# A change to a kernel

A Trainium2 kernel in raw Bass. Each change is traced through the code before it is run; then its result is given, and at the end why.

## The inputs

From the reference program:

~~~python
kernel_name = 'mk_perceiver_d1_seqx_r4_5efe26'
~~~

The reference program's inputs, by name, type and shape:

~~~text
x: float32 [1, 256, 512]
ctx_2048: float32 [1, 4096, 512]
mask_BxS2_bk0: bool [1, 4096]
L0_attn_w_qkv: float32 [512, 1536]
L0_attn_w_out: float32 [512, 512]
L0_attn_q_gain: float32 [16]
L0_ffn_gate_w: float32 [512, 64]
L0_ffn_gate_proj_w: float32 [64, 512, 192]
L0_ffn_up_proj_w: float32 [64, 512, 192]
L0_ffn_down_proj_w: float32 [64, 192, 512]
~~~

## The kernel

This version passes the check below. Parts that the changes do not touch are left out, as marked.

~~~python
import numpy as np
import concourse.bass as bass
from concourse import mybir
from contextlib import ExitStack
F32 = mybir.dt.float32
BF16 = mybir.dt.bfloat16
F32R = mybir.dt.float32r
I32 = mybir.dt.int32
U8 = mybir.dt.uint8
ALU = mybir.AluOpType
ACT = mybir.ActivationFunctionType
AX = mybir.AxisListType
P = 128
TOK, D = 256, 512
TH = TOK // P
DC = D // P
MEM = 4096
GRP = 512
NG = MEM // GRP
KC = GRP // P
HEADS, HD = 16, 32
HG = 4
EXP_N, TOPK, INTER = 64, 8, 192
TEAM = 4
TEAMS = EXP_N // TEAM
BLK = P // TEAM
RING = 4
LAPS = TEAMS // RING
EARLY = 3
FIXED = EARLY * TEAM
LATE = TEAMS - EARLY
AHEAD = 20000
MAIN_I = P
TAIL_I = INTER - MAIN_I
EPS_LN, EPS_UNIT = 1e-5, 1e-6
XSCALE = float(1.0 / np.sqrt(np.float32(D)))
BIG = 1e30
LOWEST = -3.0e38
def perceiver(nc, x, ctxm, mask, w_qkv, w_out, q_gain, gate_w, gate_proj, up_proj, down_proj,
              rope_cs, out):
    es = ExitStack()
    with es:
        def sb(name, shape, dt=F32):
            return es.enter_context(nc.sbuf_tensor(name, shape, dt))
        def sem(name):
            return es.enter_context(nc.semaphore(name))
        psum = es.enter_context(nc.psum_tensor("psum", [P, 8, 512], F32))
        bank = [psum[:, i, :] for i in range(8)]
        ident = sb("ident", [P, P])
        ident_b = sb("ident_b", [P, P], BF16)
        causal_b = sb("causal_b", [P, 3, P], BF16)
        order_row = sb("order_row", [EXP_N, EXP_N])
        order_col = sb("order_col", [EXP_N, 1])
        turn_row = sb("turn_row", [EXP_N, EXP_N])
        slot_no = sb("slot_no", [P, TOK // BLK, BLK])
        ones_b = sb("ones_b", [P, P], BF16)
        ones_f = sb("ones_f", [P, HD])
        later_b = sb("later_b", [P, TH, TOK], BF16)
        col_i = sb("col_i", [P, 1])
        row8 = sb("row8", [NG, NG])
        x_sb = sb("x_sb", [P, TH, D])
        xn = sb("xn", [P, TH, D])
        xnT = sb("xnT", [P, DC, TOK])
        stats = sb("stats", [P, TH, 6])
        meanvar = sb("meanvar", [P, TH, 2])
        rstd = sb("rstd", [P, TH])
        var_eps = sb("var_eps", [P, TH])
        root_t = sb("root_t", [P, TH])
        mask_u8 = sb("mask_u8", [NG, GRP], U8)
        bias8 = sb("bias8", [NG, GRP])
# ... lines 71 to 76 left out
        after = sb("after", [NG, 1])
        before = sb("before", [NG, 1])
        plan = sb("plan", [1, 16], I32)
        any_valid = sb("any_valid", [P, 1])
        GU_W = DC * INTER
        DOWN_AT = 2 * GU_W
        TAIL_AT = DOWN_AT + D
        SLOT_W = TAIL_AT + D // 2
        TEAM_W = TEAM * SLOT_W
# ... lines 86 to 88 left out
            def carve(shape, dt=F32):
                n = int(np.prod(shape[1:])) * (4 if dt == F32 else 2) // 4
                assert pos[0] + n <= end, (pos, n, end)
                a = store[:, pos[0]:pos[0] + n]
                pos[0] += n
                if dt != F32:
                    a = a.bitcast(dt)
                names = "abcd"[:len(shape) - 1]
                if len(names) > 1:
                    a = a.rearrange(f"p ({' '.join(names)}) -> p {' '.join(names)}",
                                    **{k: v for k, v in zip(names[:-1], shape[1:])})
                return a
            return carve
        ring = [store[:, r * TEAM_W:(r + 1) * TEAM_W].rearrange("p (e n) -> p e n", e=TEAM) for r in range(RING)]
        LAST = EARLY * TEAM_W
        END = RING * TEAM_W + 7168
# ... lines 105 to 160 left out
        a_scale = sb("a_scale", [P, TH])
        place_T = sb("place_T", [P, TOK], F32R)
        y_parts = sb("y_parts", [P, 2, D], F32R)
        w_slot = sb("w_slot", [P, 1])
        cs_sb = sb("cs_sb", [P, TH, 2, HD // 2])
        gain_sb = sb("gain_sb", [P, HEADS])
        gate_sb = sb("gate_sb", [P, DC, EXP_N])
        head_ss = sb("head_ss", [P, TH, 2 * HEADS])
        head_r = sb("head_r", [P, TH, 2 * HEADS])
        head_t = sb("head_t", [P, TH, 2 * HEADS])
        q_neg = sb("q_neg", [P, TH, HEADS])
        s_max = sb("s_max", [P, 2, TH * 4])
        s_nmax = sb("s_nmax", [P, 2, TH * 4])
        logits = sb("logits", [P, TH, EXP_N])
        top8 = sb("top8", [P, TH, 8])
        cut = sb("cut", [P, TH, EXP_N])
        ntop = sb("ntop", [P, TH])
        rsum = sb("rsum", [P, TH])
        turns = sb("turns", [1, EXP_N], I32)
        cnt_i = sb("cnt_i", [1, TEAMS], I32)
        rounds = sb("rounds", [1, TEAMS], I32)
        s_x = sem("x_loaded")
        s_mask = sem("mask_loaded")
        s_const = sem("constants_ready")
        s_gpc = sem("gpsimd_chain")
        s_dve = sem("dve_chain")
        s_dvl = sem("dve_loop_chain")
        s_flag = sem("flags_ready")
        s_pos = sem("positions_ready")
        s_pick = sem("pick_ready")
        s_list = sem("list_in_psum")
        s_plan = sem("plan_ready")
        s_xn = sem("normed_ready")
        s_xnt = sem("normedT_in_psum")
        s_xna = sem("normedT_copied_act")
        s_xnd = sem("normedT_copied_dve")
# ... lines 197 to 233 left out
        s_pv = sem("self_values_in_psum")
        s_yn = sem("heads_normed")
        s_op = sem("projection_in_psum")
        s_x2 = sem("x2_ready")
        s_lg = sem("logits_in_psum")
        s_tv = sem("top_values_ready")
        s_ex = sem("router_exp_ready")
        s_ch = sem("chosen_ready")
        s_rw = sem("router_weights_ready")
        s_rank = sem("ranks_in_psum")
        s_num = sem("sizes_in_psum")
        s_flp = sem("tables_flipped_in_psum")
        s_flc = sem("tables_flipped")
        s_tnp = sem("tables_in_turn_order_in_psum")
        s_tn = sem("tables_in_turn_order")
        s_pk0 = sem("first_pick_written")
        s_xp1 = sem("first_parts_ready")
        s_xr1 = sem("first_rest_ready")
        s_xp2 = sem("second_parts_ready")
        s_xp = sem("third_parts_ready")
        s_trn = sem("turn_table_ready")
        s_lst = sem("turn_lists_in_psum")
        s_cnt = sem("turns_and_rounds_ready")
        s_rk = sem("rank_table_ready")
        s_ap = sem("rank_less_slot_ready")
        s_pk = sem("pick_written")
        s_mx = sem("mix_written")
        s_mtp = sem("mixT_in_psum")
        s_mt = sem("mixT_ready")
        s_xg = sem("gathered_in_psum")
        s_xgc = sem("gathered_ready")
        s_w = [sem(f"weights_loaded_{r}") for r in range(RING)]
        s_gu = sem("gate_up_in_psum")
        s_si = sem("silu_ready")
        s_h = sem("hidden_ready")
        s_htp = sem("hiddenT_in_psum")
        s_ht = sem("hiddenT_ready")
        s_y = sem("expert_out_in_psum")
        s_ws = sem("slot_weight_ready")
        s_yh = sem("weighted_out_first_part")
# ... lines 274 to 277 left out
        y_half = (psum[:, 6, D // 2:], psum[:, 7, 0:D // 2])
        y_whole = psum[:, 6:8, :].rearrange("p b n -> p (b n)")[:, D // 2:D // 2 + D]
        QK_BANKS = (6, 7, 0, 1)
        PT_BANKS = (6, 7, 0)
        class Chain:
            def __init__(self, eng, s, base=0):
                self.eng, self.s, self.base, self.n = eng, s, base, 0
            def step(self, ins, wait=True):
                self.n += 1
                ins.then_inc(self.s, 1)
                if wait:
                    self.wait()
            def wait(self):
                self.eng.wait_ge(self.s, self.base + self.n)
        ctx_rows = ctxm[0].rearrange("(g c p) d -> g p c d", g=NG, p=P)
        @block.sync
        def _(sp):
            sp.dma_start(mask_u8[:, :], mask[0].rearrange("(g n) -> g n", g=NG)).then_inc(s_mask, 16)
            sp.dma_start(x_sb[:, :, :], x[0].rearrange("(h p) d -> p h d", p=P)).then_inc(s_x, 16)
            sp.wait_ge(s_plan, 1)
            n = sp.value_load(plan[0:1, 15:16], min_val=1, max_val=NG // 2)
            with sp.Fori(0, n) as i:
                pair = [sp.value_load(plan[0:1, bass.ds(i * 2 + j, 1)], min_val=0, max_val=NG - 1) for j in range(2)]
                sp.wait_ge(s_o, 2 * i + 2)
                for j, g in enumerate(pair):
                    sp.dma_start(ctx[:, j], ctx_rows[g]).then_inc(s_ctx[j], 16)
            sp.dma_start(wqkv_sb, w_qkv.rearrange("(p c) n -> p c n", c=DC)).then_inc(s_wq, 16)
            sp.dma_start(wout_sb, w_out.rearrange("(c p) n -> p c n", c=DC)).then_inc(s_wo, 16)
            sp.dma_start(gate_sb[:, :, :], gate_w.rearrange("(p c) n -> p c n", c=DC)).then_inc(s_gw, 16)
            def team_of(q):
                return [sp.value_load(turns[0:1, bass.ds(q * TEAM + j, 1)], min_val=0, max_val=EXP_N - 1) for j in range(TEAM)]
            def load_team(team, r):
                for j, e in enumerate(team):
                    lane = ring[r][:, j]
                    for dst, src in ((lane[:, 0:GU_W], gate_proj[bass.ds(e, 1)].rearrange("e (p c) n -> p (e c n)", c=DC)),
                                     (lane[:, GU_W:DOWN_AT], up_proj[bass.ds(e, 1)].rearrange("e (p c) n -> p (e c n)", c=DC)),
                                     (lane[:, DOWN_AT:TAIL_AT], down_proj[bass.ds(e, 1), 0:MAIN_I].rearrange("e r n -> (e r) n")),
                                     (lane[0:TAIL_I, TAIL_AT:SLOT_W], down_proj[bass.ds(e, 1), MAIN_I:, 0:D // 2].rearrange("e r n -> (e r) n")),
                                     (lane[TAIL_I:, TAIL_AT:SLOT_W], down_proj[bass.ds(e, 1), MAIN_I:, D // 2:].rearrange("e r n -> (e r) n"))):
                        sp.dma_start(dst, src).then_inc(s_w[r], 16)
            for r in range(EARLY - 1):
                load_team(range(r * TEAM, (r + 1) * TEAM), r)
            sp.wait_ge(s_x1, 2)
            load_team(range((EARLY - 1) * TEAM, EARLY * TEAM), EARLY - 1)
            sp.wait_ge(s_op, 2)
            sp.wait_ge(s_cnt, 2)
            load_team(team_of(EARLY), EARLY)
            done = sp.alloc_register("sp_done")
            sp.reg_mov(done, 0)
            def reload(q, r):
                count = sp.value_load(rounds[0:1, bass.ds(q - RING, 1)], min_val=1, max_val=TOK // BLK)
                sp.reg_add(done, done, count)
                team = team_of(q)
                sp.wait_ge(s_y, sp.snap(done))
                load_team(team, r)
            with sp.Fori(1, LAPS) as lap:
                for r in range(RING):
                    reload(lap * RING + r, r)
            for h in range(TH):
                sp.wait_ge(s_fin, h + 1)
                sp.dma_start(out[0, h * P:(h + 1) * P, :], x_sb[:, h]).then_inc(s_out, 16)
            sp.wait_ge(s_out, 32)
        def inverse_root(dve, ch, y, v, t):
            yi, vi = y.bitcast(I32), v.bitcast(I32)
            ch.step(dve.tensor_scalar(yi, vi, 1, None, ALU.logical_shift_right))
            ch.step(dve.tensor_scalar(yi, yi, -1.0, float(0x5F3759DF), ALU.mult, ALU.add))
            for _ in range(3):
                ch.step(dve.tensor_tensor(t, y, y, ALU.mult))
                ch.step(dve.scalar_tensor_tensor(t, t, -0.5, v, ALU.mult, ALU.mult))
                ch.step(dve.scalar_tensor_tensor(y, t, 1.5, y, ALU.add, ALU.mult))
        def rotate(eng, ch, h, src, dst, parts):
            cos = cs_sb[:, h, 0, :].unsqueeze(1).to_broadcast([P, HEADS // 2, HD // 2])
            sin = cs_sb[:, h, 1, :].unsqueeze(1).to_broadcast([P, HEADS // 2, HD // 2])
            pairs, out = (t.rearrange("p (a d) -> p a d", d=2 * HD) for t in (src, dst))
            t1, t2 = pairs[:, :, 0:HD // 2], pairs[:, :, HD // 2:HD]
            bits = [parts[:, n].rearrange("p (a d) -> p a d", d=HD // 2) for n in range(4)]
            for bit, t, f in zip(bits, (t1, t2, t1, t2), (cos, sin, sin, cos)):
                ch.step(eng.tensor_tensor(bit, t, f, ALU.mult), wait=False)
            ch.wait()
            ch.step(eng.tensor_tensor(out[:, :, 0:HD // 2], bits[0], bits[1], ALU.subtract), wait=False)
            return eng.tensor_tensor(out[:, :, HD // 2:HD], bits[2], bits[3], ALU.add)
        def half_norm(dve, ch, h):
# ... lines 360 to 371 left out
        def transpose_half(pe, b, h):
            for c in range(DC):
                last = pe.transpose(bank[b][:, c * P:(c + 1) * P], xn[:, h, c::DC], ident[:, :])
            last.then_inc(s_xnt, 1)
        def half_of_xnT(h):
            return xnT[:, :, h * P:(h + 1) * P]
        def chunks(b):
            return bank[b].rearrange("p (c t) -> p c t", c=DC)
        @block.gpsimd
        def _(pool):
            ch = Chain(pool, s_gpc)
            ch.step(pool.memset(ident[:, :], 0.0), wait=False)
            ch.step(pool.memset(ones_b[:, :], 1.0), wait=False)
            ch.step(pool.memset(ident_b[:, :], 0.0), wait=False)
            ch.step(pool.memset(causal_b[:, :, :], 0.0), wait=False)
            ch.step(pool.memset(later_b[:, :, :], 1.0), wait=True)
            pool.affine_select(out=ident[:, :], in_=ident[:, :], compare_op=ALU.not_equal, fill=1.0,
                               base=0, pattern=[[-1, P]], channel_multiplier=1).then_inc(s_const, 1)
            pool.affine_select(out=later_b[:, :, :], in_=later_b[:, :, :], compare_op=ALU.is_gt, fill=0.0,
                               base=0, pattern=[[-P, TH], [1, TOK]], channel_multiplier=-1).then_inc(s_const, 1)
            pool.iota(col_i[:, :], pattern=[[0, 1]], base=0, channel_multiplier=1,
                      allow_small_or_imprecise_dtypes=True).then_inc(s_const, 1)
# ... lines 394 to 435 left out
            pool.wait_ge(s_rw, 1)
            pool.wait_ge(s_cnt, 2)
            step = pool.alloc_register("pool_step")
            pool.reg_mov(step, 0)
            def rounds_of(q, table):
                count = pool.value_load(rounds[0:1, bass.ds(q, 1)], min_val=1, max_val=TOK // BLK)
                cols = bass.ds(q * TEAM, TEAM)
                def over_slots(t):
                    return t[:, :, cols].unsqueeze(3).to_broadcast([P, TH, TEAM, BLK])
                with pool.Fori(0, count) as r:
                    v = pool.snap(step)
                    slots = slot_no[:, bass.ds(r, 1), :].unsqueeze(1).to_broadcast([P, TH, TEAM, BLK])
                    pool.wait_ge(s_pk, v + 1)
                    pool.tensor_tensor(apart, over_slots(table[:, 1]), slots, ALU.subtract).then_inc(s_ap, 1)
                    pool.wait_ge(s_pk, v + 2)
                    pool.wait_ge(s_mtp, v + 1)
                    pool.tensor_tensor(mix_t, pick_t, over_slots(table[:, 0]), ALU.mult).then_inc(s_mx, 1)
                    pool.reg_add(step, step, 1)
            with pool.Fori(0, EARLY) as q:
                rounds_of(q, rw_rank)
            pool.wait_ge(s_tn, 1)
            with pool.Fori(EARLY, TEAMS) as q:
                rounds_of(q, turned)
            pool.wait_ge(s_pk, pool.snap(step) + 1)
            pool.tensor_tensor(apart, apart, apart, ALU.subtract).then_inc(s_ap, 1)
        @block.vector
        def _(dve):
            ch = Chain(dve, s_dve)
            dve.memset(place_T[:, :].bitcast(F32), 0.0).then_inc(s_mt, 1)
            dve.memset(y_parts[:, :, :].bitcast(F32), 0.0).then_inc(s_yl, 1)
            for h in range(TH):
                dve.memset(bank[4 + 2 * h], 0.0).then_inc(s_o, 1)
            ch.step(dve.memset(o_acc, 0.0), wait=False)
            ch.step(dve.memset(alpha[:, :], 0.0), wait=False)
            ch.step(dve.memset(l_run[:, :], 0.0), wait=False)
            ch.step(dve.memset(m_run[:, :], LOWEST), wait=False)
            dve.wait_ge(s_const, 4)
            ch.step(dve.tensor_copy(col_b[:, :], col_i[0:EXP_N, :]), wait=False)
            dve.wait_ge(s_mask, 16)
            dve.tensor_reduce(flag_b[:, :], mask_u8[:, :], AX.X, ALU.max).then_inc(s_flag, 1)
            dve.wait_ge(s_flag, 1)
            ch.step(dve.tensor_copy(flag[:, :], flag_b[:, :]), wait=False)
            ch.step(dve.tensor_scalar(bias8[:, :], mask_u8[:, :], 1.0, BIG, ALU.subtract, ALU.mult))
            dve.wait_ge(s_pos, 1)
            ch.step(dve.tensor_scalar(after[:, :], col_i[0:NG, :], bank[2][0:NG, 1:2], bank[2][0:NG, 0:1], ALU.add, ALU.subtract))
            ch.step(dve.tensor_scalar(before[:, :], bank[2][0:NG, 0:1], after[:, :], flag[:, :], ALU.subtract, ALU.mult))
            dve.tensor_scalar(pick_b[:, :], row8[:, :], after[:, :], before[:, :], ALU.subtract, ALU.is_equal).then_inc(s_pick, 1)
            ch.step(dve.tensor_scalar(pick[:, :], row8[:, :], after[:, :], before[:, :], ALU.subtract, ALU.is_equal), wait=False)
            ch.step(dve.tensor_scalar(any_valid[:, :], bank[2][:, 1:2], 1.0, None, ALU.min), wait=False)
            ch.step(dve.memset(plan[:, :], 0))
            half_n = plan[0:1, 15:16]
            ch.step(dve.tensor_scalar(half_n, bank[2][0:1, 1:2], 1.0, None, ALU.add))
            ch.step(dve.tensor_scalar(half_n, half_n, 1, None, ALU.arith_shift_right))
            ch.step(dve.tensor_scalar(half_n, half_n, 1.0, None, ALU.max))
# ... lines 490 to 498 left out
            STEPS = 13
            with dve.Fori(0, n) as i:
                lc = Chain(dve, s_dvl, base=i * STEPS)
                for h in range(TH):
                    dve.wait_ge(s_o, 2 * i + h + 1)
                    dve.scalar_tensor_tensor(o_acc[:, h], o_acc[:, h], alpha[:, h:h + 1], bank[4 + 2 * h],
                                             ALU.mult, ALU.add).then_inc(s_oc, 1)
                for j in range(2):
                    dve.tensor_scalar(bias_g[:, j], bias8[:, :], pick[:, bass.ds(2 * i + j, 1)], None,
                                      ALU.mult).then_inc(s_bias, 1)
                def copy_ctxT(j):
                    for c in (1, 3):
                        dve.wait_ge(s_t, 2 * DC * i + DC * j + c + 1)
                        dve.tensor_copy(ctxT[:, j, c], bank[c]).then_inc(s_td, 1)
                def first_max(h):
                    hs = slice(h, h + 1)
                    dve.wait_ge(s_s, 4 * i + h + 1)
                    lc.step(dve.tensor_reduce(m_grp[:, 0, hs], bank[4 + 2 * h], AX.X, ALU.max))
                    lc.step(dve.tensor_tensor(m_low[:, hs], m_run[:, hs], m_grp[:, 0, hs], ALU.max), wait=False)
                def second_max(h):
                    hs = slice(h, h + 1)
                    dve.wait_ge(s_s, 4 * i + 2 + h + 1)
                    lc.step(dve.tensor_reduce(m_grp[:, 1, hs], bank[5 + 2 * h], AX.X, ALU.max))
                    dve.tensor_scalar(nbias[:, hs], m_grp[:, 1, hs], m_low[:, hs], -XSCALE, ALU.max, ALU.mult).then_inc(s_nb, 1)
                    lc.step(dve.tensor_tensor(m_new[:, hs], m_low[:, hs], m_grp[:, 1, hs], ALU.max))
                    dve.tensor_tensor(m_diff[:, hs], m_run[:, hs], m_new[:, hs], ALU.subtract).then_inc(s_md, 1)
                def copy_probsT(h):
                    dve.wait_ge(s_pt, 4 * i + 2 * h + 2)
                    dve.tensor_copy(probsT[:, h, 1], bank[2 * h + 1].rearrange("p (k t) -> p k t", k=KC)).then_inc(s_ptd, 1)
# ... lines 528 to 535 left out
                dve.wait_ge(s_md, 2 * i + 2)
                lc.step(dve.tensor_copy(m_run[:, :], m_new[:, :]), wait=False)
                dve.wait_ge(s_al, 2 * i + 2)
                lc.step(dve.tensor_tensor(l_old[:, :], l_run[:, :], alpha[:, :], ALU.mult), wait=False)
                lc.step(dve.tensor_tensor(r_pair[:, :], r_sum[:, :, 0], r_sum[:, :, 1], ALU.add))
                lc.step(dve.tensor_tensor(l_run[:, :], l_old[:, :], r_pair[:, :], ALU.add))
# ... lines 542 to 545 left out
            for h in range(TH):
                ch.step(dve.scalar_tensor_tensor(x_sb[:, h], o_acc[:, h], a_scale[:, h:h + 1], x_sb[:, h],
                                                 ALU.mult, ALU.add), wait=False)
            ch.wait()
            for h in range(TH):
                dve.wait_ge(s_o, 2 * n + h + 1)
                dve.scalar_tensor_tensor(x_sb[:, h], bank[4 + 2 * h], o_scale[:, h:h + 1], x_sb[:, h],
                                         ALU.mult, ALU.add).then_inc(s_x1, 1)
                dve.wait_ge(s_x1, h + 1)
                half_norm(dve, ch, h)
# ... lines 556 to 558 left out
            for h in range(TH):
                dve.wait_ge(s_sq, 2 * h + 2)
                keys = qk_n[:, h, D:2 * D]
                ch.step(rotate(dve, ch, h, bank[3 * h + 1], keys, rotk), wait=False)
                ch.step(dve.tensor_reduce(head_ss[:, h], squares[:, h].rearrange("p (a d) -> p a d", d=HD), AX.X, ALU.add))
                ch.step(dve.tensor_scalar(head_ss[:, h], head_ss[:, h], EPS_UNIT, None, ALU.add))
# ... lines 565 to 572 left out
                last.then_inc(s_rotk, 1)
                ch.step(dve.tensor_scalar(q_neg[:, h], head_r[:, h, 0:HEADS], -1.0, None, ALU.mult), wait=False)
            for g in (1, 3):
                dve.wait_ge(s_qkp, g + 1)
                dve.tensor_copy(qkT[:, g, :], bank[QK_BANKS[g]]).then_inc(s_qkd, 1)
            def row_max(u):
                g, p = u // 2, u % 2
                b, banks, heads = g % 2, slice(2 + 2 * p, 4 + 2 * p), slice(2 * p, 2 * p + 2)
                top = s_max[:, b].rearrange("p (h r) -> p h r", h=TH)
                dve.wait_ge(s_sc, u + 1)
                ch.step(dve.tensor_reduce(top[:, 1, heads], psum[:, banks, 0:2 * P], AX.X, ALU.max), wait=False)
                ch.step(dve.tensor_reduce(top[:, 0, heads], psum[:, banks, 2 * P:3 * P], AX.X, ALU.max))
                dve.tensor_tensor(s_nmax[:, b].rearrange("p (h r) -> p h r", h=TH)[:, :, heads], top[:, :, heads],
                                  q_neg[:, :, 4 * g + 2 * p:4 * g + 2 * p + 2], ALU.mult).then_inc(s_nm, 1)
            row_max(0)
            row_max(1)
            for g in range(HG):
# ... lines 590 to 598 left out
                ch.step(dve.reciprocal(y_inv, bank[1][:, TOK:2 * TOK]))
                dve.tensor_tensor(xnT[:, g, :], bank[1][:, 0:TOK], y_inv, ALU.mult).then_inc(s_yn, 1)
            for h in range(TH):
                dve.wait_ge(s_op, h + 1)
                dve.tensor_tensor(x_sb[:, h], x_sb[:, h], bank[4 + h], ALU.add).then_inc(s_x2, 1)
                dve.wait_ge(s_x2, h + 1)
                half_norm(dve, ch, h)
# ... lines 606 to 609 left out
            for h in range(TH):
                dve.wait_ge(s_lg, h + 1)
                ch.step(dve.tensor_copy(logits[:, h], bank[h][:, 0:EXP_N]))
                ch.step(dve.max(top8[:, h], logits[:, h]))
                dve.tensor_scalar(ntop[:, h:h + 1], top8[:, h, 0:1], -1.0, None, ALU.mult).then_inc(s_tv, 1)
                ch.step(dve.match_replace(cut[:, h], top8[:, h], logits[:, h], LOWEST))
                dve.tensor_tensor(chosen_b[:, h], cut[:, h], logits[:, h], ALU.not_equal).then_inc(s_ch, 1)
            dve.wait_ge(s_ch, 2)
            dve.wait_ge(s_ex, 2)
            ch.step(dve.tensor_tensor(rexp, rexp, chosen_b, ALU.mult))
            ch.step(dve.tensor_reduce(rsum[:, :], rexp, AX.X, ALU.add))
            ch.step(dve.reciprocal(rsum[:, :], rsum[:, :]))
            dve.tensor_tensor(rw, rexp, rsum[:, :].unsqueeze(2).to_broadcast([P, TH, EXP_N]), ALU.mult).then_inc(s_rw, 1)
            dve.wait_ge(s_rank, 1)
            dve.scalar_tensor_tensor(rank, bank[2][:, 0:TH * EXP_N].rearrange("p (h e) -> p h e", h=TH), 1.0,
                                     chosen_b, ALU.add, ALU.mult).then_inc(s_rk, 1)
            dve.wait_ge(s_tables, 11)
            dve.wait_ge(s_rk, 1)
            dve.tensor_tensor(pick_0, rank[:, :, 0:TEAM].unsqueeze(3).to_broadcast([P, TH, TEAM, BLK]),
                              slot_no[:, 0:1, :].unsqueeze(1).to_broadcast([P, TH, TEAM, BLK]), ALU.is_equal).then_inc(s_pk0, 1)
            dve.wait_ge(s_num, 1)
            n_col, n_row = bank[3][0:EXP_N, 0:1], bank[3][0:EXP_N, EXP_N:2 * EXP_N]
            ch.step(dve.tensor_scalar(size_key[0:EXP_N], n_col, float(EXP_N), order_col[:, :], ALU.mult, ALU.add), wait=False)
            ch.step(dve.scalar_tensor_tensor(size_keys[0:EXP_N], n_row, float(EXP_N), order_row[:, :], ALU.mult, ALU.add), wait=False)
            ch.step(dve.tensor_copy(size[0:EXP_N], n_col))
            ch.step(dve.tensor_scalar(larger[0:EXP_N], size_keys[0:EXP_N], size_key[0:EXP_N], None, ALU.is_gt))
            ch.step(dve.tensor_reduce(place[0:EXP_N], larger[0:EXP_N], AX.X, ALU.add))
            dve.tensor_scalar(turn[0:EXP_N], turn_row[:, :], place[0:EXP_N], None, ALU.is_equal).then_inc(s_trn, 1)
            dve.wait_ge(s_lst, 1)
            lists = bank[1][0:1, 0:2 * EXP_N]
            ch.step(dve.tensor_reduce(cnt_i[:, :], lists[:, EXP_N:].rearrange("p (q e) -> p q e", e=TEAM), AX.X, ALU.max))
            ch.step(dve.tensor_scalar(cnt_i[:, :], cnt_i[:, :], float(BLK - 1), None, ALU.add))
            ch.step(dve.tensor_scalar(cnt_i[:, :], cnt_i[:, :], BLK.bit_length() - 1, None, ALU.arith_shift_right))
            dve.tensor_scalar(rounds[:, :], cnt_i[:, :], 1.0, None, ALU.max).then_inc(s_cnt, 1)
            dve.tensor_copy(turns[:, :], lists[:, 0:EXP_N]).then_inc(s_cnt, 1)
            def write_pick():
                dve.tensor_scalar(pick_t, apart, 0.0, None, ALU.is_equal).then_inc(s_pk, 1)
            dve.wait_ge(s_cnt, 2)
            dve.wait_ge(s_ap, 1)
            write_pick()
            step = dve.alloc_register("dve_step")
            dve.reg_mov(step, 0)
            with dve.Fori(0, TEAMS) as q:
                count = dve.value_load(rounds[0:1, bass.ds(q, 1)], min_val=1, max_val=TOK // BLK)
                with dve.Fori(0, count):
                    v = dve.snap(step)
                    dve.wait_ge(s_ap, v + 2)
                    dve.wait_ge(s_xg, v + 1)
                    dve.wait_ge(s_mx, v + 1)
                    write_pick()
                    dve.wait_ge(s_si, v + 1)
                    dve.tensor_tensor(hid[:, 0:MAIN_I], silu[:, 0:MAIN_I], bank[0][:, INTER:INTER + MAIN_I], ALU.mult)
                    dve.tensor_tensor(hid_tails, silu[:, MAIN_I:].unsqueeze(1).to_broadcast([P, 2, TAIL_I]),
                                      bank[0][:, INTER + MAIN_I:2 * INTER].unsqueeze(1).to_broadcast([P, 2, TAIL_I]),
                                      ALU.mult).then_inc(s_h, 1)
                    dve.wait_ge(s_htp, v + 1)
                    dve.tensor_copy(hidT, bank[1][:, 0:2 * P].rearrange("p (k s) -> p k s", k=2)).then_inc(s_ht, 1)
                    dve.wait_ge(s_mtp, v + 2)
                    dve.tensor_reduce(w_slot[:, :], bank[2][:, 0:TOK], AX.X, ALU.add).then_inc(s_ws, 1)
                    dve.wait_ge(s_y, v + 1)
                    dve.tensor_scalar(place_T[:, :], bank[2][:, 0:TOK], 0.0, None, ALU.not_equal).then_inc(s_mt, 1)
                    dve.wait_ge(s_yh, v + 1)
                    dve.scalar_tensor_tensor(y_parts[:, 1], y_whole, w_slot[:, :], y_parts[:, 0], ALU.mult, ALU.subtract).then_inc(s_yl, 1)
                    dve.reg_add(step, step, 1)
            for h in range(TH):
                dve.wait_ge(s_mm, h + 1)
                dve.tensor_tensor(x_sb[:, h], x_sb[:, h], bank[4 + h], ALU.add).then_inc(s_fin, 1)
        @block.scalar
        def _(act):
# ... lines 679 to 685 left out
                def copy_ctxT(j):
                    for c in (0, 2):
                        act.wait_ge(s_t, 2 * DC * i + DC * j + c + 1)
                        act.activation(ctxT[:, j, c], bank[c], ACT.Copy).then_inc(s_ta, 1)
                def exps(h):
                    act.wait_ge(s_nb, 2 * i + h + 1)
                    for j in range(2):
                        act.activation(probs[:, h, j], bank[4 + 2 * h + j], ACT.Exp, bias=nbias[:, h:h + 1], scale=XSCALE,
                                       accum_out=r_sum[:, h, j:j + 1]).then_inc(s_p, 1)
                def decay(h):
                    act.wait_ge(s_md, 2 * i + h + 1)
                    act.activation(alpha[:, h:h + 1], m_diff[:, h:h + 1], ACT.Exp, scale=XSCALE).then_inc(s_al, 1)
                def copy_probsT(h):
                    act.wait_ge(s_pt, 4 * i + 2 * h + 1)
                    act.activation(probsT[:, h, 0], bank[2 * h].rearrange("p (k t) -> p k t", k=KC), ACT.Copy).then_inc(s_pta, 1)
# ... lines 701 to 722 left out
            def self_exp(u):
                g, p = u // 2, u % 2
                b = g % 2
                act.wait_ge(s_nm, u + 1)
                if g >= 2:
                    act.wait_ge(s_spt, 3 * (g - 1))
                for r in (2 * p, 2 * p + 1):
                    for half, cols in ((1, slice(0, 2 * P)), (0, slice(2 * P, 3 * P))):
                        act.activation(s_probs[:, b, r, cols], bank[2 + r][:, cols], ACT.Exp,
                                       bias=s_nmax[:, b, 4 * half + r:4 * half + r + 1],
                                       scale=head_r[:, half, 4 * g + r:4 * g + r + 1]).then_inc(s_e, 1)
            self_exp(0)
            self_exp(1)
# ... lines 736 to 751 left out
                act.activation(xparts[:, h, 1], rest[:, h], ACT.Copy).then_inc(s_xp2, 1)
            for h in range(TH):
                act.wait_ge(s_tv, h + 1)
                act.activation(rexp[:, h], logits[:, h], ACT.Exp, bias=ntop[:, h:h + 1]).then_inc(s_ex, 1)
            def copy_gathered():
                act.activation(xs, bank[3].rearrange("p (c s) -> p c s", c=DC), ACT.Copy).then_inc(s_xgc, 1)
            act.wait_ge(s_flp, 1)
            act.activation(flipped[0:EXP_N], bank[7][0:EXP_N, :].rearrange("p (a h t) -> p a h t", a=2, h=TH), ACT.Copy).then_inc(s_flc, 1)
            act.wait_ge(s_xg, 1)
            copy_gathered()
            act.wait_ge(s_tnp, 1)
            act.activation(turned, bank[6][:, 0:4 * EXP_N].rearrange("p (a h e) -> p a h e", a=2, h=TH), ACT.Copy).then_inc(s_tn, 1)
            act.wait_ge(s_cnt, 2)
            step = act.alloc_register("act_step")
            act.reg_mov(step, 0)
            with act.Fori(0, TEAMS) as q:
                count = act.value_load(rounds[0:1, bass.ds(q, 1)], min_val=1, max_val=TOK // BLK)
                with act.Fori(0, count):
                    v = act.snap(step)
                    act.wait_ge(s_gu, v + 1)
                    act.activation(silu, bank[0][:, 0:INTER], ACT.Silu).then_inc(s_si, 1)
                    act.wait_ge(s_xg, v + 2)
                    copy_gathered()
                    act.wait_ge(s_y, v + 1)
                    act.wait_ge(s_ws, v + 1)
                    act.activation(y_parts[:, 0], y_whole, ACT.Copy, scale=w_slot[:, :]).then_inc(s_yh, 1)
                    act.reg_add(step, step, 1)
        @block.tensor
        def _(pe):
            pe.wait_ge(s_const, 4)
            pe.wait_ge(s_flag, 1)
            pe.matmul(bank[2][0:NG, 0:1], later_b[0:NG, 0, 0:NG], flag_b[:, :], start=True, stop=True)
            pe.matmul(bank[2][:, 1:2], ones_b[0:NG, :], flag_b[:, :], start=True, stop=True).then_inc(s_pos, 1)
            pe.wait_ge(s_pick, 1)
            pe.matmul(bank[3][0:1, 0:NG], col_b[0:NG, :], pick_b[:, :], start=True, stop=True).then_inc(s_list, 1)
            for h in range(TH):
                pe.wait_ge(s_xn, h + 1)
                transpose_half(pe, 5 + 2 * h, h)
            pe.wait_ge(s_plan, 1)
            n = pe.value_load(plan[0:1, 15:16], min_val=1, max_val=NG // 2)
            pe.wait_ge(s_xna, 1)
            with pe.Fori(0, n) as i:
                def transpose_ctx(j):
                    pe.wait_ge(s_ctx[j], 16 * (i + 1))
                    for c in range(DC):
                        for k in range(KC):
                            last = pe.transpose(bank[c][:, k * P:(k + 1) * P], ctx[:, j, k, c::DC], ident[:, :])
                        last.then_inc(s_t, 1)
                def scores(j, h):
                    b = bank[4 + 2 * h + j]
                    pe.matmul(b, ones_b[0:NG, :], bias_g[:, j], start=True, stop=False)
                    for c in range(DC):
                        if h == 0:
                            pe.wait_ge(s_td if c % 2 else s_ta, 4 * i + 2 * j + c // 2 + 1)
                        last = pe.matmul(b, xnT[:, c, h * P:(h + 1) * P], ctxT[:, j, c], start=False, stop=(c == DC - 1))
                    last.then_inc(s_s, 1)
                def transpose_probs(h, j):
                    pe.wait_ge(s_p, 4 * i + 2 * h + j + 1)
                    for k in range(KC):
                        last = pe.transpose(bank[2 * h + j][:, k * P:(k + 1) * P], probs[:, h, j, k * P:(k + 1) * P], ident[:, :])
                    last.then_inc(s_pt, 1)
                def read_out(h, j):
                    pe.wait_ge(s_ptd if j else s_pta, 2 * i + h + 1)
                    for k in range(KC):
                        last = pe.matmul(bank[4 + 2 * h], probsT[:, h, j, k], ctx[:, j, k],
                                         start=(j == 0 and k == 0), stop=(j == 1 and k == KC - 1))
                    if j:
                        last.then_inc(s_o, 1)
# ... lines 820 to 837 left out
            def project(h, j):
                for c in range(DC):
                    last = pe.matmul(bank[3 * h + j], xnT[:, c, h * P:(h + 1) * P], wqkv_sb[:, c, j * D:(j + 1) * D],
                                     start=(c == 0), stop=(c == DC - 1))
                last.then_inc(s_qkv, 1)
# ... lines 843 to 853 left out
            def transpose_heads(h):
                pe.wait_ge(s_rotq, h + 1)
                pe.wait_ge(s_rotk, h + 1)
                for g in range(HG):
                    for j in range(2):
                        last = pe.transpose(bank[QK_BANKS[g]][:, j * TOK + h * P:j * TOK + (h + 1) * P],
                                            qk_n[:, h, j * D + g * P:j * D + (g + 1) * P], ident[:, :])
                    if h:
                        last.then_inc(s_qkp, 1)
# ... lines 863 to 887 left out
            def transpose_self(u):
                g, p = u // 2, u % 2
                if g and p == 0:
                    pe.wait_ge(s_spa, 2 * g)
                    pe.wait_ge(s_spd, g)
                for r in (2 * p, 2 * p + 1):
                    pe.wait_ge(s_e, 8 * g + 2 * r + 2)
                    for j in range(3):
                        last = pe.transpose(bank[PT_BANKS[j]][:, r * P:(r + 1) * P],
                                            s_probs[:, g % 2, r, j * P:(j + 1) * P], ident[:, :])
                        if r == 3:
                            last.then_inc(s_spt, 1)
# ... lines 900 to 930 left out
            for h in range(TH):
# ... lines 932 to 938 left out
                last.then_inc(s_lg, 1)
            def mix(start=False, stop=False):
                for h in range(TH):
                    for part in range(2):
                        last = pe.matmul(bank[4 + h], place_T[:, h * P:(h + 1) * P], y_parts[:, part],
                                         start=start and part == 0, stop=stop and part == 1)
                    if stop:
                        last.then_inc(s_mm, 1)
# ... lines 947 to 955 left out
            for dst, left, right in ((bank[3][0:EXP_N, EXP_N:2 * EXP_N], lambda h: ones_b[:, 0:EXP_N], lambda h: chosen_b[:, h]),
                                     (bank[3][0:EXP_N, 0:1], lambda h: chosen_b[:, h], lambda h: ones_b[:, 0:1])):
                for h in range(TH):
                    last = pe.matmul(dst, left(h), right(h), start=(h == 0), stop=(h == TH - 1))
            last.then_inc(s_num, 1)
            for a, ready in ((0, s_rw), (1, s_rk)):
# ... lines 962 to 965 left out
            def gather(chosen_slots):
                for c in range(DC):
                    for k, (part, h) in enumerate((part, h) for part in range(3) for h in range(TH)):
                        last = pe.matmul(bank[3][:, c * P:(c + 1) * P],
                                         xparts[:, h, part, c, :], chosen_slots[:, h], start=(k == 0), stop=(k == 3 * TH - 1))
                last.then_inc(s_xg, 1)
            pe.wait_ge(s_xp, 2)
            pe.wait_ge(s_pk0, 1)
            pe.wait_ge(s_trn, 1)
            gather(pick_0)
            pe.matmul(bank[1][0:1, 0:EXP_N], col_i[0:EXP_N, :], turn[0:EXP_N], start=True, stop=True)
            pe.matmul(bank[1][0:1, EXP_N:2 * EXP_N], size[0:EXP_N], turn[0:EXP_N], start=True, stop=True).then_inc(s_lst, 1)
            pe.wait_ge(s_flc, 1)
            for a in range(2):
                for h in range(TH):
                    at = (a * TH + h) * EXP_N
                    last = pe.matmul(bank[6][:, at:at + EXP_N], flipped[0:EXP_N, a, h], turn[0:EXP_N], start=True, stop=True)
            last.then_inc(s_tnp, 1)
            pe.wait_ge(s_cnt, 2)
            step = pe.alloc_register("pe_step")
            pe.reg_mov(step, 0)
            def team_rounds(q, r, loads):
                pe.wait_ge(s_w[r], 16 * 5 * TEAM * loads)
                count = pe.value_load(rounds[0:1, bass.ds(q, 1)], min_val=1, max_val=TOK // BLK)
                with pe.Fori(0, count):
                    v = pe.snap(step)
                    pe.wait_ge(s_xgc, v + 1)
                    for c in range(DC):
                        for e in range(TEAM):
                            quarter = slice(e * BLK, (e + 1) * BLK)
                            w = ring[r][:, e, 0:DOWN_AT].rearrange("p (g c n) -> p g c n", g=2, c=DC)
                            last = pe.matmul(bank[0][quarter, 0:2 * INTER], xs[:, c, quarter], w[:, :, c, :],
                                             start=(c == 0), stop=(c == DC - 1))
                    last.then_inc(s_gu, 1)
                    pe.wait_ge(s_pk, v + 3)
                    gather(pick_t)
                    pe.wait_ge(s_mx, v + 1)
                    pe.wait_ge(s_mt, v + 1)
                    for h in range(TH):
                        last = pe.transpose(bank[2][:, h * P:(h + 1) * P], mix_t[:, h].rearrange("p e s -> p (e s)"), ident[:, :])
                    last.then_inc(s_mtp, 1)
                    pe.wait_ge(s_h, v + 1)
                    for k in range(2):
                        last = pe.transpose(bank[1][:, k * P:(k + 1) * P], hid[:, k * P:(k + 1) * P], ident[:, :])
                    last.then_inc(s_htp, 1)
                    pe.wait_ge(s_yl, v + 1)
                    mix()
                    pe.wait_ge(s_ht, v + 1)
                    for k in range(2):
                        for half in range(2):
                            for e in range(TEAM):
                                quarter = slice(e * BLK, (e + 1) * BLK)
                                rows = slice(0, P) if k == 0 else slice(half * TAIL_I, (half + 1) * TAIL_I)
                                at = TAIL_AT if k else DOWN_AT + half * (D // 2)
                                last = pe.matmul(y_half[half][quarter, :], hidT[rows, k, quarter],
                                                 ring[r][rows, e, at:at + D // 2], start=(k == 0), stop=(k == 1))
                    last.then_inc(s_y, 1)
                    pe.reg_add(step, step, 1)
            with pe.Fori(0, LAPS) as lap:
                for r in range(RING):
                    team_rounds(lap * RING + r, r, lap + 1)
            pe.wait_ge(s_yl, pe.snap(step) + 1)
            pe.wait_ge(s_mt, pe.snap(step) + 1)
            mix(stop=True)
_INS = ['x', 'ctx_2048', 'mask_BxS2_bk0', 'L0_attn_w_qkv', 'L0_attn_w_out', 'L0_attn_q_gain', 'L0_ffn_gate_w',
        'L0_ffn_gate_proj_w', 'L0_ffn_up_proj_w', 'L0_ffn_down_proj_w']
def kernel(**inputs):
    import numpy as _np
    import concourse.bacc as _bacc
    from concourse import mybir as _mybir
    from concourse.bass_utils import run_bass_kernel_spmd as _run
    nc = _bacc.Bacc("TRN2", target_bir_lowering=False, num_devices=1)
    arrays, args = {}, []
    for name in _INS:
        a = _np.ascontiguousarray(inputs[name])
        arrays[f"in_{name}_dram"] = a
        args.append(nc.dram_tensor(f"in_{name}_dram", a.shape, _mybir.dt.from_np(a.dtype), kind="ExternalInput").ap())
    inv_freq = _np.float32(10000.0) ** (-_np.arange(HD // 2, dtype=_np.float32) / _np.float32(HD // 2))
    theta = _np.arange(TOK, dtype=_np.float32)[:, None] * inv_freq[None, :]
    arrays["rope_dram"] = _np.stack([_np.cos(theta), _np.sin(theta)], axis=1).astype(_np.float32)
    args.append(nc.dram_tensor("rope_dram", (TOK, 2, HD // 2), _mybir.dt.float32, kind="ExternalInput").ap())
    args.append(nc.dram_tensor("out_0_dram", (1, TOK, D), _mybir.dt.float32, kind="ExternalOutput").ap())
    perceiver(nc, *args)
    r = _run(nc, [arrays], core_ids=[0])
    return r.results[0]["out_0_dram"]
~~~

## The check

Each version is built for the chip and then run in the instruction-level simulator with its race detector on. The run must end, and the outputs must be finite and agree with the reference within bounds. A version can fail by a data race, a semaphore race, a deadlock, NaN or inf, wrong values, a read of memory that it has not written, or a refusal by the build. The simulator fills memory that was never written with NaN and refuses most reads of bytes that still belong to an earlier tile.

## Change 1, to the kernel above

~~~diff
--- before.py
+++ after.py
@@ -52,6 +52,7 @@
         order_row = sb("order_row", [EXP_N, EXP_N])
         order_col = sb("order_col", [EXP_N, 1])
         turn_row = sb("turn_row", [EXP_N, EXP_N])
+        warm = sb("warm", [1, 1])
         slot_no = sb("slot_no", [P, TOK // BLK, BLK])
         ones_b = sb("ones_b", [P, P], BF16)
         ones_f = sb("ones_f", [P, HD])
@@ -178,6 +179,9 @@
         rsum = sb("rsum", [P, TH])
         turns = sb("turns", [1, EXP_N], I32)
         cnt_i = sb("cnt_i", [1, TEAMS], I32)
+        radix = sb("radix", [1, TEAMS])
+        spare = sb("spare", [1, TEAMS])
+        packs = sb("packs", [1, 2], I32)
         rounds = sb("rounds", [1, TEAMS], I32)
         s_x = sem("x_loaded")
         s_mask = sem("mask_loaded")
@@ -246,6 +250,7 @@
         s_flc = sem("tables_flipped")
         s_tnp = sem("tables_in_turn_order_in_psum")
         s_tn = sem("tables_in_turn_order")
+        s_warm = sem("silu_table_in")
         s_pk0 = sem("first_pick_written")
         s_xp1 = sem("first_parts_ready")
         s_xr1 = sem("first_rest_ready")
@@ -290,6 +295,10 @@
             def wait(self):
                 self.eng.wait_ge(self.s, self.base + self.n)
         ctx_rows = ctxm[0].rearrange("(g c p) d -> g p c d", g=NG, p=P)
+        def tail_of(lane, e, half):
+            cols = slice(half * (D // 2), (half + 1) * (D // 2))
+            return (lane[half * TAIL_I:(half + 1) * TAIL_I, TAIL_AT:SLOT_W],
+                    down_proj[bass.ds(e, 1), MAIN_I:, cols].rearrange("e r n -> (e r) n"))
         @block.sync
         def _(sp):
             sp.dma_start(mask_u8[:, :], mask[0].rearrange("(g n) -> g n", g=NG)).then_inc(s_mask, 16)
@@ -306,14 +315,13 @@
             sp.dma_start(gate_sb[:, :, :], gate_w.rearrange("(p c) n -> p c n", c=DC)).then_inc(s_gw, 16)
             def team_of(q):
                 return [sp.value_load(turns[0:1, bass.ds(q * TEAM + j, 1)], min_val=0, max_val=EXP_N - 1) for j in range(TEAM)]
-            def load_team(team, r):
+            def load_team(team, r, tails=2):
                 for j, e in enumerate(team):
                     lane = ring[r][:, j]
-                    for dst, src in ((lane[:, 0:GU_W], gate_proj[bass.ds(e, 1)].rearrange("e (p c) n -> p (e c n)", c=DC)),
-                                     (lane[:, GU_W:DOWN_AT], up_proj[bass.ds(e, 1)].rearrange("e (p c) n -> p (e c n)", c=DC)),
-                                     (lane[:, DOWN_AT:TAIL_AT], down_proj[bass.ds(e, 1), 0:MAIN_I].rearrange("e r n -> (e r) n")),
-                                     (lane[0:TAIL_I, TAIL_AT:SLOT_W], down_proj[bass.ds(e, 1), MAIN_I:, 0:D // 2].rearrange("e r n -> (e r) n")),
-                                     (lane[TAIL_I:, TAIL_AT:SLOT_W], down_proj[bass.ds(e, 1), MAIN_I:, D // 2:].rearrange("e r n -> (e r) n"))):
+                    parts = [(lane[:, 0:GU_W], gate_proj[bass.ds(e, 1)].rearrange("e (p c) n -> p (e c n)", c=DC)),
+                             (lane[:, GU_W:DOWN_AT], up_proj[bass.ds(e, 1)].rearrange("e (p c) n -> p (e c n)", c=DC)),
+                             (lane[:, DOWN_AT:TAIL_AT], down_proj[bass.ds(e, 1), 0:MAIN_I].rearrange("e r n -> (e r) n"))]
+                    for dst, src in parts + [tail_of(lane, e, half) for half in range(tails)]:
                         sp.dma_start(dst, src).then_inc(s_w[r], 16)
             for r in range(EARLY - 1):
                 load_team(range(r * TEAM, (r + 1) * TEAM), r)
@@ -329,7 +337,7 @@
                 sp.reg_add(done, done, count)
                 team = team_of(q)
                 sp.wait_ge(s_y, sp.snap(done))
-                load_team(team, r)
+                load_team(team, r, tails=1)
             with sp.Fori(1, LAPS) as lap:
                 for r in range(RING):
                     reload(lap * RING + r, r)
@@ -461,6 +469,8 @@
         @block.vector
         def _(dve):
             ch = Chain(dve, s_dve)
+            for q in range(TEAMS // 2):
+                ch.step(dve.memset(radix[:, q::TEAMS // 2], float(8 ** q)), wait=False)
             dve.memset(place_T[:, :].bitcast(F32), 0.0).then_inc(s_mt, 1)
             dve.memset(y_parts[:, :, :].bitcast(F32), 0.0).then_inc(s_yl, 1)
             for h in range(TH):
@@ -642,6 +652,9 @@
             ch.step(dve.tensor_scalar(cnt_i[:, :], cnt_i[:, :], BLK.bit_length() - 1, None, ALU.arith_shift_right))
             dve.tensor_scalar(rounds[:, :], cnt_i[:, :], 1.0, None, ALU.max).then_inc(s_cnt, 1)
             dve.tensor_copy(turns[:, :], lists[:, 0:EXP_N]).then_inc(s_cnt, 1)
+            dve.wait_ge(s_cnt, 2)
+            ch.step(dve.scalar_tensor_tensor(spare[:, :], rounds[:, :], -1.0, radix[:, :], ALU.add, ALU.mult))
+            dve.tensor_reduce(packs[:, :], spare[:, :].rearrange("p (w q) -> p w q", w=2), AX.X, ALU.add).then_inc(s_cnt, 1)
             def write_pick():
                 dve.tensor_scalar(pick_t, apart, 0.0, None, ALU.is_equal).then_inc(s_pk, 1)
             dve.wait_ge(s_cnt, 2)
@@ -764,7 +777,8 @@
             act.wait_ge(s_cnt, 2)
             step = act.alloc_register("act_step")
             act.reg_mov(step, 0)
-            with act.Fori(0, TEAMS) as q:
+            act.activation(warm[:, :], warm[:, :], ACT.Silu).then_inc(s_warm, 1)
+            def rounds_of(q):
                 count = act.value_load(rounds[0:1, bass.ds(q, 1)], min_val=1, max_val=TOK // BLK)
                 with act.Fori(0, count):
                     v = act.snap(step)
@@ -776,6 +790,17 @@
                     act.wait_ge(s_ws, v + 1)
                     act.activation(y_parts[:, 0], y_whole, ACT.Copy, scale=w_slot[:, :]).then_inc(s_yh, 1)
                     act.reg_add(step, step, 1)
+            rounds_of(0)
+            with act.Fori(1, LAPS) as lap:
+                for r in range(RING):
+                    act.wait_ge(s_y, act.snap(step))
+                    for j in range(TEAM):
+                        e = act.value_load(turns[0:1, bass.ds((lap * RING + r) * TEAM + j, 1)], min_val=0, max_val=EXP_N - 1)
+                        dst, src = tail_of(ring[r][:, j], e, 1)
+                        act.dma_start(dst, src).then_inc(s_w[r], 16)
+                    rounds_of(lap * RING + r - EARLY)
+            with act.Fori(TEAMS - EARLY, TEAMS) as q:
+                rounds_of(q)
         @block.tensor
         def _(pe):
             pe.wait_ge(s_const, 4)
@@ -981,12 +1006,14 @@
                     at = (a * TH + h) * EXP_N
                     last = pe.matmul(bank[6][:, at:at + EXP_N], flipped[0:EXP_N, a, h], turn[0:EXP_N], start=True, stop=True)
             last.then_inc(s_tnp, 1)
-            pe.wait_ge(s_cnt, 2)
+            pe.wait_ge(s_cnt, 3)
+            word = [pe.value_load(packs[0:1, w:w + 1], min_val=0, max_val=8 ** (TEAMS // 2) - 1) for w in range(2)]
             step = pe.alloc_register("pe_step")
             pe.reg_mov(step, 0)
-            def team_rounds(q, r, loads):
+            left = pe.alloc_register("pe_counts_left")
+            def team_rounds(r, loads):
                 pe.wait_ge(s_w[r], 16 * 5 * TEAM * loads)
-                count = pe.value_load(rounds[0:1, bass.ds(q, 1)], min_val=1, max_val=TOK // BLK)
+                count = pe.snap((pe.snap(left) & 7) + 1, min_val=1, max_val=TOK // BLK)
                 with pe.Fori(0, count):
                     v = pe.snap(step)
                     pe.wait_ge(s_xgc, v + 1)
@@ -1021,9 +1048,12 @@
                                                  ring[r][rows, e, at:at + D // 2], start=(k == 0), stop=(k == 1))
                     last.then_inc(s_y, 1)
                     pe.reg_add(step, step, 1)
-            with pe.Fori(0, LAPS) as lap:
-                for r in range(RING):
-                    team_rounds(lap * RING + r, r, lap + 1)
+                pe.reg_mov(left, pe.snap(left) >> 3)
+            for w in range(2):
+                pe.reg_mov(left, word[w])
+                with pe.Fori(w * LAPS // 2, (w + 1) * LAPS // 2) as lap:
+                    for r in range(RING):
+                        team_rounds(r, lap + 1)
             pe.wait_ge(s_yl, pe.snap(step) + 1)
             pe.wait_ge(s_mt, pe.snap(step) + 1)
             mix(stop=True)
~~~

### Trace

1. Hunks in order.
 - `warm = sb("warm", [1, 1])`: new fp32 SBUF tensor.
 - `radix`, `spare` [1,16] fp32 and `packs` [1,2] int32: new SBUF tensors.
 - `s_warm`: new semaphore.
 - `tail_of(lane, e, half)`: address helper for the tail rows of `down_proj`.
 - `load_team(team, r, tails=2)`: the number of tail DMAs becomes a parameter; `reload` passes `tails=1`.
 - Vector: eight strided memsets of `radix` at the start of `ch`.
 - Vector: after `turns`, a wait on `s_cnt` 2, a write of `spare`, and a reduce into `packs` that raises `s_cnt` to 3.
 - Scalar: one Silu on `warm`, then the team loop is split into `rounds_of(0)`, laps 1..3 with four tail DMAs per team, and teams 13..15.
 - Tensor: waits for `s_cnt` 3, loads two words, and takes each count from `left` instead of `rounds`.

2. `warm`. The only added uses are the declaration and `act.activation(warm[:, :], warm[:, :], ACT.Silu).then_inc(s_warm, 1)`. The input operand is `warm` itself. Who writes it first? The name does not exist before this change, so no unchanged line, printed or left out, can write under it. The diff adds memsets for `radix` only. `es.enter_context(nc.sbuf_tensor(...))` keeps every tensor alive to the end of the kernel, so `warm` does not inherit bytes from a released tensor. The four bytes on partition 0 are therefore unwritten when ScalarE reads them, and hold NaN. Silu of NaN is NaN. Nothing downstream reads `warm`, but the read itself is the event that the check names. The instruction sits outside any loop and conditional, after `act.wait_ge(s_cnt, 2)`, so it executes exactly once in every run.

3. `radix` contents. `radix[:, q::8]` covers elements q and q+8, value 8**q: 1, 8, ..., 2097152 in both halves. All 16 elements are written. The memsets are issued with `wait=False`, but `Chain.wait` waits on a running total on `s_dve`, so `ch.step(dve.memset(plan[:, :], 0))` already waits past them, long before `spare`.

4. Packing arithmetic. `rounds` is 1..8, so `(rounds - 1) * 8**q` is 0..7 times the radix. The sum over eight is at most 8**8 - 1 = 16777215, below 2^24, so fp32 is exact. `packs[0]` covers teams 0..7, `packs[1]` teams 8..15. Input `rounds` is ordered by `dve.wait_ge(s_cnt, 2)`, and `spare` by the waiting step. An int32 output of an add reduce has exact values here; whether the builder objects to that dtype for an add is not shown, and the Trainium skill does not say.

5. Unpacking on Tensor. `left` = word 0; team 0 takes `(left & 7) + 1`, then `left >> 3` after its rounds. Seven shifts later, team 7 (lap 1, r 3) sees its own digit. With LAPS = 4, `Fori(0, 2)` then `Fori(2, 4)` cover teams 0..7 and 8..15, with `left` reloaded between. Loads stay `lap + 1` = 1..4. Counts match those that the other engines read from `rounds`.

6. `s_cnt`. Does the third increment satisfy an older wait too early? The order on Vector is `rounds`, `turns`, then a wait for 2, then `packs`. The value 2 is only reached by the first two, and 3 only after the wait. Tensor's wait for 3 is met by `packs` alone.

7. Scalar's slot reuse. After `rounds_of(0)`, `step` = c0. Lap 1, r 0: `act.wait_ge(s_y, act.snap(step))` waits for team 0's last down matmul, then four DMAs put team 4's second tail half into rows 64..127 of `ring[0]`. Then `rounds_of(1)`. At r 1 `step` = c0+c1 and slot 1 gets team 5. Middle trip, lap 2, r 2: team 10 into slot 2, after teams 0..6 are finished; slot 2 held team 6. Last, lap 3, r 3: team 15 into slot 3 after team 11, then `rounds_of(12)`, and the final loop does 13, 14, 15. Every team is run once and no slot is overwritten while in use.

8. `s_w[r]` totals. A reload from SP gives 4 lanes × 4 DMAs × 16 = 256, and ACT gives 4 × 16 = 64, together 320 = `16 * 5 * TEAM`. Could one lap's increments meet the preceding lap's wait? Both queues wait on `s_y` for the slot's preceding team first, and Tensor passed that team's `s_w` wait before raising `s_y`. The full sum is required, so completion order between the two queues does not matter. SP writes rows 0..63 of the tail and ACT rows 64..127: disjoint bytes.

9. Deadlock. Does Scalar issue team 4's tail in time? It needs only `s_y` at c0, which Tensor reaches with teams already loaded. Within a round, Scalar's `s_xg` wait for v+2 is met by the gather of that same round. Team q's tail is issued before Scalar enters team q-3, so Tensor never waits on a tail that Scalar cannot reach.

10. ACT DMAs. These are plain fp32 HBM-to-SBUF copies, and the Trainium skill's DMA page assigns plain transfers from ACT to hardware descriptor generation, so they are legal. `turns` is read after `s_cnt` 2, which covers its write.

11. Weighing. The tail split, packing and semaphore totals close. The int32 add reduce leaves a small chance of a build refusal. The fault of step 2 is certain on every schedule: `warm` is read before anything writes it. It may be reported through the NaN that it yields, but the cause is a never-written read. Were the simulator to overlook it, the NaN would stay in `warm` and the outputs would be right. The forecast is a failure on the read of unwritten `warm`.

Verdict before the run: it reads memory that it has not written, or goes out of bounds (chance of passing: 7 in 100).

### Result

The version was refused by the build.

~~~text
ValueError: Not accumulating in float32! This might be a precision bug. Fix or silence `with nc.allow_low_precision(reason=...):`
  line 1078, in kernel: perceiver(nc, *args)
  line 469, in perceiver: @block.vector
  line 657, in _: dve.tensor_reduce(packs[:, :], spare[:, :].rearrange("p (w q) -> p w q", w=2), AX.X, ALU.add).then_inc(s_cnt, 1)
~~~

## Trying a fix

The builder refuses an adding `tensor_reduce` whose output is not float32, unless `nc.allow_low_precision(reason=...)` allows it. Line 657 of the message is the change's `tensor_reduce` of `spare` into `packs` with `ALU.add`; `packs` is declared `I32`, while `spare` is fp32. Step 4 left this refusal open. The older int32 reduce into `cnt_i` uses `ALU.max` and is not named. A repair must sum in fp32 and convert afterwards, because Tensor loads `packs` as integers. The first two elements of `radix` can hold the sums: its only read is finished by the waiting step on `spare`. The copy to `packs` then raises `s_cnt` to 3. Separately, `warm` is read by Silu before any write, as step 2 found. Vector can clear it, early in `ch`, before the waits that precede the `s_cnt` increments on which Scalar waits.

~~~diff
--- before.py
+++ after.py
@@ -470,4 +470,5 @@
         def _(dve):
             ch = Chain(dve, s_dve)
+            ch.step(dve.memset(warm[:, :], 0.0), wait=False)
             for q in range(TEAMS // 2):
                 ch.step(dve.memset(radix[:, q::TEAMS // 2], float(8 ** q)), wait=False)
@@ -655,5 +656,6 @@
             dve.wait_ge(s_cnt, 2)
             ch.step(dve.scalar_tensor_tensor(spare[:, :], rounds[:, :], -1.0, radix[:, :], ALU.add, ALU.mult))
-            dve.tensor_reduce(packs[:, :], spare[:, :].rearrange("p (w q) -> p w q", w=2), AX.X, ALU.add).then_inc(s_cnt, 1)
+            ch.step(dve.tensor_reduce(radix[:, 0:2], spare[:, :].rearrange("p (w q) -> p w q", w=2), AX.X, ALU.add))
+            dve.tensor_copy(packs[:, :], radix[:, 0:2]).then_inc(s_cnt, 1)
             def write_pick():
                 dve.tensor_scalar(pick_t, apart, 0.0, None, ALU.is_equal).then_inc(s_pk, 1)
~~~

The add now has an fp32 output, and each sum is at most 16777215, so the conversion to int32 is exact. Both new steps enter the running total of `ch`, and `s_cnt` still ends at 3. Silu reads a zero ordered through `s_cnt`. No SBUF is added. The remaining risk is in code not yet built: register shifts and masks on Tensor, and DMAs from Scalar inside its loop. A pass is likely. Chance of passing: 82 in 100.

The patched version passed the check.

The patched version passed, so an fp32 sum followed by a `tensor_copy` to int32 clears the refusal; nothing was run on a chip. The patch cures the fault for the check and keeps the packing, at the price of one more waited step and one copy on Vector, and of the radix values in the first two elements. The memset of `warm` was not tested alone, so its need rests on the code. The try says that a repair must sum in fp32 and convert afterwards; that is one repair and not the only one, because the message also offers `nc.allow_low_precision(reason=...)`, which was not tried.

## Why change 1 failed

The deciding rule comes from the message: an adding `tensor_reduce` must have a float32 output, unless it is explicitly allowed otherwise. The test is on the output's dtype, whatever the values. Before the change, the adding reductions whose outputs have a printed declaration wrote fp32 tensors such as `rsum`, and `cnt_i` took a maximum. The sum was exact: the Trainium skill's Vector engine page gives fp32 computation, exact for integers below 2^24.

On a chip. The build refuses this version, so no program exists and nothing reaches a chip.

The trace in hindsight. Step 4 reached the deciding line and left it open: "whether the builder objects to that dtype for an add is not shown". Step 11 then called it "a small chance of a build refusal". The check lists "a refusal by the build" among the ways to fail, and the printed code shows an `I32` output beside an adding operation. Proving the values exact did not answer a test made on the output dtype.

Step 11 also ranked wrongly. A build refusal comes before any read in the simulator, so the read of `warm` in step 2 could not be met first. That second fault is supported by the code, but no run showed it; the patched version writes `warm` first. The packing range in step 4 and the total of 320 in step 8 recount correctly.

To carry over. When a change adds a `tensor_reduce` with `ALU.add`, check the declared dtype of its output: unless the code allows it with `nc.allow_low_precision`, the builder refuses a non-float32 output there even when every value is exact. Weigh such a build check before any fault that needs the program to run.
